# A change to a kernel

A Trainium2 kernel in raw Bass. Each change is traced through the code before it is run; then its result is given, and at the end why.

## The inputs

The reference program's inputs, by name, type and shape:

~~~text
x: float32 [12500, 64]
src: int32 [200000]
dst: int32 [200000]
edge_attr_16: float32 [200000, 16]
edge_attr_32: float32 [200000, 32]
edge_weight: float32 [200000]
L1_gnn_u: float32 [16, 1]
L1_gnn_W1: float32 [97, 128]
L1_gnn_b1: float32 [128]
L1_gnn_W2: float32 [128, 64]
L1_gnn_b2: float32 [64]
L2_gnn_W1: float32 [64, 64]
L2_gnn_b1: float32 [64]
L2_gnn_W2: float32 [64, 64]
L2_gnn_b2: float32 [64]
L3_gnn_W_node: float32 [64, 64]
L3_gnn_W_edge: float32 [16, 4]
L3_gnn_attn_src: float32 [4, 16]
L3_gnn_attn_dst: float32 [4, 16]
L3_gnn_ln_gamma: float32 [64]
L3_gnn_ln_beta: float32 [64]
~~~

## The kernel

This version passes the check below. Parts that the changes do not touch are left out, as marked.

~~~python
import concourse.bass as bass
from concourse import mybir
from contextlib import ExitStack
P = 128
N_NODES, N_EDGES, D = 12500, 200000, 64
KN = -(-N_NODES // P)
NP = KN * P
J = 16
Q = 4
NB = -(-N_EDGES // (P * 2 * J))
L = NB * 2 * J
R = 4
NBLK = 2 * NB
CHUNKS = tuple((c, min(c + P, L)) for c in range(0, L, P))
TURNS, REST = NBLK // R, NBLK % R
EP = P * L
E32, E16, HEADS, HID = 32, 16, 4, 128
HD = D // HEADS
LOW = 128
HIGH = NP // LOW
TW = D + E32 + 1
W01 = D + 2 * E32
W3 = D + HEADS
W3S = D + 2 * HEADS
HS = HD + 1
# ... lines 26 to 33 left out
ADDED = {
    "state": 2 * NB, "stored0": 16 * NB, "stored1": 16 * NB,
# ... lines 36 to 39 left out
    "onehots": 2 * NB, "onehots_used": 2 * NB, "flag": 1, "flagrow": 1, "chain": (J - 1) * NBLK,
# ... lines 41 to 45 left out
ORDER.update(dict.fromkeys(("onehots", "onehots_used"), ("dst", "src")))
ORDER.update(dict.fromkeys(("flag", "flagrow"), ("dst", "src")))
# ... lines 48 to 56 left out
    c0, c1 = PARTS[part]
# ... lines 58 to 72 left out
class Steps:
# ... lines 74 to 77 left out
    def done(self, ins):
        ins.then_inc(self.sem, 1)
# ... lines 80 to 83 left out
def bc(ap, n):
    return ap.rearrange("p (a o) -> p a o", o=1).to_broadcast([ap.shape[0], ap.shape[1], n])
def bf(ap, n):
    return ap.rearrange("p (o a) -> p o a", o=1).to_broadcast([ap.shape[0], n, ap.shape[1]])
def program(nc, a, out):
    with ExitStack() as ctx:
# ... lines 90 to 98 left out
        adst_at_start = dram("adst_at_start", (EP, HEADS))
# ... lines 100 to 102 left out
        states = {g: dram(f"states_{g}", (EP + 1, w)) for g, w in
                  (("src", W01), ("c1", D), ("c2", D), ("at", W3S))}
        table = {"c1": dram("table_c1", (NP, D)), "c2": dram("table_c2", (NP, D)),
                 "at": dram("table_at", (NP, W3))}
        adst_table = dram("adst_table", (NP, HEADS))
        bound = {(o, w): dram(f"{w}_{o}", (HIGH, LOW)) for o in ("src", "dst") for w in ("start", "end")}
        x = sb("x", [P, KN * D])
        hrows = sb("hrows", [P, KN * W3])
        arena_a = sb("arena_a", [P, KN * W01])
# ... lines 112 to 114 left out
        digits = {(o, w): sb(f"{w}_{o}", [P, L + J], bf16) for o in ("src", "dst") for w in ("hi", "lo")}
        same_dst = sb("same_dst", [P, L])
        decay = sb("decay", [P, L])
        src_i = decay[:, :].bitcast(i32)
# ... lines 119 to 126 left out
        conv_rows = hrows[:, KN * HEADS:KN * HEADS + KN * D]
        before = sb("before", [P, P])
        after = sb("after", [P, P])
# ... lines 130 to 134 left out
        nstart = {o: sb(f"nstart_{o}", [P, KN]) for o in ("src", "dst")}
        nend = {o: sb(f"nend_{o}", [P, KN]) for o in ("src", "dst")}
        has = {o: sb(f"has_{o}", [P, KN]) for o in ("src", "dst")}
        end_i = {o: sb(f"end_i_{o}", [P, KN], i32) for o in ("src", "dst")}
# ... lines 139 to 142 left out
        flagrow = {o: sb(f"flagrow_{o}", [P, P]) for o in ("src", "dst")}
# ... lines 144 to 153 left out
        first_end = {o: sb(f"first_end_{o}", [P, 1]) for o in ("src", "dst")}
        fix_from = {o: sb(f"fix_from_{o}", [P, 1], i32) for o in ("src", "dst")}
        fix_to = {o: sb(f"fix_to_{o}", [P, 1], i32) for o in ("src", "dst")}
        fix_tmp = sb("fix_tmp", [P, 2])
        fix_rows = sb("fix_rows", [P, W01])
        fix_exp = sb("fix_exp", [P, 2 * HEADS])
# ... lines 160 to 167 left out
        wc = {"c1": sb("wc1", [D, D]), "c2": sb("wc2", [D, D]), "at": sb("wnode", [D, D])}
        bc1 = sb("bc1", [D, 1])
        bc2 = sb("bc2", [P, D])
        wedge = sb("wedge", [P, J // 2 * HEADS])
# ... lines 172 to 176 left out
        first_adst = sb("first_adst", [P, HEADS])
# ... lines 178 to 181 left out
        sel_blk = sb("sel_blk", [P, 2, J])
        def carve(tensor, parts, dt=f32):
            at, got = 0, {}
            for name, size in parts:
                got[name] = tensor[:, at:at + size]
                at += size
# ... lines 188 to 201 stand in the diff
                                ("ids0", J * P), ("ids1", J * P), ("hi_t1", J * P)])
        ranking = carve(hrows, [("snap0", J * LOW), ("snap1", J * LOW), ("hi_t0", J * P)])
        ids_in = [early[f"ids{h}"] for h in range(2)]
        hi_t = [ranking["hi_t0"][0:HIGH, :], early["hi_t1"][0:HIGH, :]]
        snap = [ranking[f"snap{h}"][0:HIGH, :] for h in range(2)]
        parts_sb, bases = snap
# ... lines 208 to 212 left out
        xb = [early[f"xb{h}"].rearrange("p (j f) -> p j f", f=D) for h in range(2)]
        iota_hi = early["ih"].bitcast(bf16).rearrange("p (n t) -> p n t", t=Q)
        iota_lo = early["il"].bitcast(bf16).rearrange("p (n t) -> p n t", t=Q)
        def in_groups(table):
            return table.rearrange("p (g n) t -> p g n t", g=1).to_broadcast([P, J // Q, table.shape[1], Q])
        def spread(digit, n):
            return digit.rearrange("p (g o t) -> p g o t", o=1, t=Q).to_broadcast([P, J // Q, n, Q])
        def one(onehot, k):
            return onehot[:, k // Q, :, k % Q]
        late = carve(hrows, [(f"tb{h}", J * TW) for h in range(R)])
        tb = [late[f"tb{h}"].rearrange("p (j f) -> p j f", f=TW) for h in range(R)]
        late = carve(arena_a, [("st0", J * W01), ("st1", J * W01), *((f"g{r}", J * W3) for r in range(R)),
                               ("a16_0", J * E16), ("a16_1", J * E16), ("a16t0", J * E16), ("a16t1", J * E16),
                               ("sc0", J * HEADS), ("sc1", J * HEADS), ("lk", HEADS * (J + 1)),
                               ("fw", HEADS * (J + 1)), ("mx", HEADS * (J + 1)), ("df", HEADS * (J + 1)),
                               ("ex", HEADS * (J + 1)), ("msk0", HEADS * (J + 1) + 1),
                               ("msk1", HEADS * (J + 1) + 1), ("tmp", W3)])
# ... lines 230 to 236 stand in the diff
        hist4 = [bank[q][0:HIGH, :] for q in range(J // Q)]
        hist = [hist4[k // Q][:, k % Q * LOW:(k % Q + 1) * LOW] for k in range(J)]
        p_cnt = [bank[J // Q + q] for q in range(J // Q)]
        p_small = bank[7]
        p_turned = [bank[1 + h][:, 0:J * E16] for h in range(2)]
        p_score = [bank[3 + h][:, 0:J * HEADS] for h in range(2)]
        S = {}
        def s(name):
            if name not in S:
                S[name] = sem(name)
            return S[name]
        mrep = chunk_max_t[:, 0:W3S]
        work = carve(arena_b, [("t0", GT * P), ("t1", GT * P), ("r0", GT * P), ("r1", GT * P),
                               ("y", PK * D), ("s", PK * D), ("adst", KN * HEADS), ("e", PK * HEADS)])
        block = ctx.enter_context(nc.Block())
        def by_head(rows3):
            return rows3[:, :, 0:W3].rearrange("p k (c d) -> p k c d", d=HS)
        def slots(name):
            return late[name].rearrange("p (c j) -> p c j", j=J + 1)
# ... lines 256 to 262 left out
        def _(sp):
            src_v = a["src"].rearrange("(p l) -> p l", p=P)
            dst_v = a["dst"].rearrange("(p l) -> p l", p=P)
# ... lines 266 to 269 left out
            sp.dma_start(decay[:, :], a["w"].rearrange("(p l) -> p l", p=P)).then_inc(s("w_loaded"), 16)
# ... lines 271 to 277 left out
            sp.dma_start(rows_of(adst_at_start, HEADS).rearrange("p (n z) -> p n z", n=7),
                         bf(zeros[:, 0:L * HEADS // 7], 7)).then_inc(s("zeroed"), 16)
            for g, rows_g in states.items():
# ... lines 281 to 283 left out
            def rep(v):
                return v.rearrange("(o n) -> o n", o=1).to_broadcast([P, v.shape[0]])
# ... lines 286 to 291 left out
            sp.dma_start(u0[:, :], a["u"][0:1, :].to_broadcast([HID, 1])).then_inc(wl, 16)
# ... lines 293 to 300 left out
            for j in range(J // 2):
                sp.dma_start(wedge[j * E16:(j + 1) * E16, j * HEADS:(j + 1) * HEADS], a["W_edge"])\
# ... lines 303 to 309 left out
            for to, held in ((ids_rows, ids_turned), (hi_rows, hi_turned)):
                sp.dma_start(to[0:whole, :].rearrange("(c t) p -> t c p", t=P),
                             held[:, 0:whole].rearrange("t (c p) -> t c p", p=P)).then_inc(s("ids_out"), 16)
                sp.dma_start(to[whole:L, :], held[0:rest, whole:whole + P]).then_inc(s("ids_out"), 16)
            for n, o in enumerate(("dst", "src")):
# ... lines 315 to 325 left out
            def to_all(rows_t, n, parts):
                return rows_t[n * J:(n + 1) * J, :].rearrange("(o t) p -> o (t p)", o=1).to_broadcast([parts, J * P])
            def load_a32(n):
                if n >= R:
                    sp.wait_ge(*scattered(n))
                sp.dma_start(rows[n % R][:, :, D:D + E32], a32_v[:, n * J:(n + 1) * J, :])\
                  .then_inc(s(f"a32_in{n % R}"), 16)
            for n in range(NBLK):
# ... lines 334 to 344 left out
            load_a32(NBLK - 1)
            for n in range(NBLK, NBLK + R):
# ... lines 347 to 355 left out
            def body(i, blocks=R, more=True):
                for h in range(blocks):
                    if more:
                        if later(i) or h >= 2:
                            sp.wait_ge(s("state"), i * R + h - 1)
# ... lines 361 to 363 left out
            def write_src(b, h):
                sp.wait_ge(s("state"), b + 1)
# ... lines 366 to 377 left out
            def write(i, h, g, w):
                sp.wait_ge(s("state"), upto(g, "state") + i * 2 + h + 1)
# ... lines 380 to 386 left out
            for g, w in (("c1", D), ("c2", D), ("at", W3S)):
                tw = W3 if g == "at" else D
# ... lines 389 to 395 left out
                if g == "at":
# ... lines 397 to 399 left out
                    sp.dma_start(arena_b[:, 0:L * HEADS], rows_of(adst_at_start, HEADS))\
# ... lines 401 to 404 left out
                if g == "at":
                    for n in range(3):
                        load_a16(n)
                    for n in range(NBLK):
                        write(n // 2, n % 2, g, w)
                        if n + 3 < NBLK:
# ... lines 411 to 421 left out
        def _(pool):
# ... lines 423 to 436 left out
            def first_ends(o, ids):
                pool.indirect_dma_start(out=first_end[o][:, :], out_offset=None,
                                        in_=bound[o, "end"].rearrange("h (l o) -> (h l) o", o=1),
                                        in_offset=AT(ap=ids, axis=0)).then_inc(s(f"first_end_{o}"), 16)
            first_ends("dst", dst_i[:, 1:2])
            for n in range(NBLK):
# ... lines 443 to 449 stand in the diff
                        .then_inc(s(f"scattered{r}"), 16)
            def node_states(g, w, o):
                for h in range(2):
                    pool.wait_ge(s(f"stored{h}"), upto(g, f"stored{h}") + 16 * NB)
                pool.indirect_dma_start(out=fix_rows[:, 0:w], out_offset=None, in_=states[g],
                                        in_offset=AT(ap=fix_from[o][:, 0:1], axis=0)).then_inc(s("fix_in"), 16)
# ... lines 456 to 472 left out
            for g, w in (("c1", D), ("c2", D), ("at", W3)):
                if g == "at":
                    for p in range(len(PARTS)):
                        pool.wait_ge(s("table"), upto("at", "table") + p + 1)
                        for k in range(*columns(p)):
                            pool.indirect_dma_start(out=adst_at_start, out_offset=AT(ap=start_i[:, k:k + 1], axis=0),
                                                    in_=work["adst"][:, k * HEADS:(k + 1) * HEADS], in_offset=None,
# ... lines 480 to 487 left out
                for n in range(NBLK):
                    if n >= R:
                        pool.wait_ge(s("state"), upto(g, "state") + n - R + 1)
# ... lines 491 to 495 left out
                node_states(g, W3S if g == "at" else D, "dst")
# ... lines 497 to 502 left out
        def turned_act(act, g, p, i):
            n, rows_in, q = groups(p)[i][1], (3 * E32 if g == "mlp" else D), (FIRST[g, p] + i) % 2
            act.wait_ge(s("turned"), FIRST[g, p] + i + 1)
            to, got = work[f"t{q}"][0:rows_in, 0:n * P], bank[1 + q][0:rows_in, 0:n * P]
            if g == "c2":
                ins = act.activation(to, got, ACT.Relu, bias=bc1[:, 0:1])
            else:
                ins = act.activation(to, got, ACT.Copy)
            ins.then_inc(s("group_t"), 1)
# ... lines 512 to 519 left out
        def attention_act(act):
            def mask_of(n):
                act.activation(msk[n % 2][:, 0:HEADS * (J + 1)].rearrange("p (c j) -> p c j", j=J + 1)[:, :, 1:J + 1],
                               bf(same_dst[:, n * J:(n + 1) * J], HEADS), ACT.Copy).then_inc(s("at_mask"), 1)
            def edges_turned(n):
# ... lines 525 to 527 left out
                act.activation(a16t[n % 2], p_turned[n % 2], ACT.Copy).then_inc(s("edges_t"), 1)
# ... lines 529 to 531 left out
            for n in range(NBLK):
                if n + 1 < NBLK:
# ... lines 534 to 538 left out
                act.activation(late["ex"], late["df"], ACT.Exp).then_inc(s("at_exp"), 1)
                g3 = gb[n % R].rearrange("p (j w) -> p j w", w=W3)
                act.activation(by_head(g3)[:, :, :, HD], slots("df")[:, :, 1:J + 1].rearrange("p c j -> p j c"),
                               ACT.Exp).then_inc(s("at_exp"), 1)
            act.wait_ge(s("at_chunk_args"), 1)
            act.activation(chunk_t1[0:W3S, :], chunk_t1[0:W3S, :], ACT.Exp).then_inc(s("at_chunk_exp"), 1)
            act.activation(chunk_t2[0:W3S, :], chunk_t2[0:W3S, :], ACT.Exp).then_inc(s("at_chunk_exp"), 1)
# ... lines 546 to 548 left out
        def _(act):
            for c, (t0, t1) in enumerate(CHUNKS):
                w = t1 - t0
                act.wait_ge(s("ids_spread"), 2 * c + 1)
                act.activation(ids_turned[0:w, c * P:(c + 1) * P], bank[1 + c % 3][0:w, 0:P], ACT.Copy)\
                    .then_inc(s("ids_copied"), 1)
                act.wait_ge(s("ids_spread"), 2 * c + 2)
                act.activation(hi_turned[0:w, c * P:(c + 1) * P], bank[4 + c % 3][0:w, 0:P], ACT.Copy)\
                    .then_inc(s("ids_copied"), 1)
            act.wait_ge(s("w_loaded"), 16)
            act.activation(decay[:, :], decay[:, :], ACT.Exp, scale=-1.0).then_inc(s("decay_ready"), 1)
            def snapped(n):
                act.wait_ge(s("hist_added"), n + 1)
                for q in range(J // Q):
                    ins = act.activation(snap[n % 2][:, q * Q * LOW:(q + 1) * Q * LOW], hist4[q], ACT.Copy)
                ins.then_inc(s("snap_ready"), 1)
            snapped(0)
            for n in range(NBLK):
                if n + 1 < NBLK:
                    snapped(n + 1)
                if n >= R:
                    act.wait_ge(*scattered(n))
                for k in range(J):
# ... lines 572 to 579 stand in the diff
            for g, p in DENSE:
                if g == "mlp":
                    for i in range(len(groups(p))):
                        turned_act(act, g, p, i)
                        if i == 1:
                            if p:
                                rstd(act, p - 1)
# ... lines 587 to 597 left out
        def _(pe):
            for n, o in enumerate(("dst", "src")):
                if n == 0:
                    pe.wait_ge(s("consts"), 1)
                    pe.wait_ge(s("ids_ready"), 1)
                    for c, (t0, t1) in enumerate(CHUNKS):
# ... lines 604 to 607 left out
                        pe.matmul(bank[4 + c % 3][0:t1 - t0, 0:P], digits["src", "hi"][:, t0:t1], ident_b[:, :],
# ... lines 609 to 612 left out
                streams = 1 if o == "dst" else J
                if o == "dst":
                    pe.matmul(hist[0], zero_b[:, 0:HIGH], zero_b[:, 0:LOW], start=True, stop=False)
                else:
                    for q in range(J // Q):
                        pe.matmul(hist4[q], zero_b[:, 0:HIGH], bf(zero_b[:, 0:LOW], Q), start=True, stop=False)
                def body(i):
                    for h in range(2):
                        pe.wait_ge(s("onehots"), upto(o, "onehots") + i * 2 + h + 1)
                        for k in range(J):
                            last = pe.matmul(hist[k % streams], one(oh_hi[h], k), one(oh_lo[h], k), start=False, stop=False)
                        last.then_inc(s("onehots_used"), 1)
                turns(pe, body)
                if o == "dst":
                    last = pe.matmul(hist[0], zero_b[:, 0:HIGH], zero_b[:, 0:LOW], start=False, stop=True)
                else:
                    for q in range(J // Q):
                        last = pe.matmul(hist4[q], zero_b[:, 0:HIGH], bf(zero_b[:, 0:LOW], Q), start=False, stop=True)
                last.then_inc(s("hist_ready"), 1)
# ... lines 632 to 634 left out
                if o == "dst":
# ... lines 636 to 639 left out
            for q in range(J // Q):
                last = pe.matmul(hist4[q], ident[0:HIGH, 0:HIGH], bases[:, q * Q * LOW:(q + 1) * Q * LOW], start=True,
                                 stop=True)
            last.then_inc(s("hist_added"), 1)
            for n in range(NBLK):
                h = n % 2
                pe.wait_ge(s("tile_onehots"), n + 1)
                pe.wait_ge(s("snap_ready"), n + 1)
                for k in range(J):
                    last = pe.matmul(hist[k], one(oh_hi[h], k), one(oh_lo[h], k), start=False, stop=True,
                                     skip_group_check=True)
                last.then_inc(s("hist_added"), 1)
# ... lines 652 to 658 stand in the diff
                                         start=True, stop=True)
                    last.then_inc(s("counted"), 1)
            def flagrow_src():
                pe.wait_ge(s("flag"), upto("src", "flag") + 1)
                pe.matmul(p_small[:, 128:256], ones[:, :], diag[:, :], start=True, stop=True)\
                  .then_inc(s("flagrow"), 1)
# ... lines 665 to 683 left out
            def turn_group(g, p, i):
# ... lines 685 to 688 left out
                for t in range(n):
                    rows_in = source(g, c0 + t)
                    last = pe.matmul(bank[1 + q][0:rows_in.shape[1], t * P:(t + 1) * P], rows_in, ident[:, :],
                                     start=True, stop=True, is_transpose=True)
                last.then_inc(s("turned"), 1)
            def dense(g, p):
# ... lines 695 to 697 left out
                for i, (c0, n) in enumerate(groups(p)):
# ... lines 699 to 712 left out
                    for t in range(n):
                        last = pe.matmul(bank[5 + at % 2][:, t * D:(t + 1) * D], turned[:, t * P:(t + 1) * P], w[:, :],
                                         start=True, stop=True)
                    last.then_inc(s("prod"), 1)
# ... lines 717 to 727 left out
            half = J // 2 * E16
            def turn_edges(n):
# ... lines 730 to 733 left out
                for m in range(2):
                    last = pe.matmul(p_turned[h][:, m * P:(m + 1) * P], a16[h][:, m * half:(m + 1) * half], ident[:, :],
                                     start=True, stop=True, is_transpose=True)
                last.then_inc(s("edges_turned"), 1)
            pe.wait_ge(s("at_begun"), 1)
            pe.wait_ge(s("wedge_in"), 16 * (J // 2))
            for n in range(NBLK):
# ... lines 741 to 744 left out
                for m in range(2):
                    last = pe.matmul(p_score[n % 2][:, m * J // 2 * HEADS:(m + 1) * J // 2 * HEADS],
                                     a16t[n % 2][:, m * P:(m + 1) * P], wedge[:, :], start=True, stop=True)
                last.then_inc(s("edges_scored"), 1)
            carries("at", W3S)
        @block.vector
        def _(v):
            chain = [0]
            def link(ins):
                chain[0] += 1
                ins.then_inc(s("v_chain"), 1)
                v.wait_ge(s("v_chain"), chain[0])
# ... lines 757 to 768 left out
            link(v.tensor_copy(iota_lo, bc(iota[:, 0:LOW], Q)))
            link(v.tensor_scalar(iota_hi, bc(iota[:, 0:HIGH], Q), float(LOW), None, ALU.mult))
# ... lines 771 to 777 left out
            for o, ids in (("dst", dst_i[:, 1:L + 1]), ("src", src_in)):
                link(v.tensor_scalar(t_i, ids, LOW - 1, None, ALU.bitwise_and))
                link(v.tensor_copy(digits[o, "lo"][:, 0:L], t_i))
                link(v.tensor_scalar(t_i, ids, -LOW, None, ALU.bitwise_and))
                link(v.tensor_copy(digits[o, "hi"][:, 0:L], t_i))
                for w in ("hi", "lo"):
                    link(v.memset(digits[o, w][:, L:L + J], 0.0))
# ... lines 785 to 787 left out
            link(v.tensor_tensor(same_dst[:, :], dst_i[:, 1:L + 1], dst_i[:, 0:L], ALU.is_equal))
# ... lines 789 to 806 left out
            def of_dst():
                link(v.tensor_tensor(degree[:, :], nend["dst"][:, :], nstart["dst"][:, :], ALU.subtract))
                link(v.tensor_scalar(degree[:, :], degree[:, :], 1.0, None, ALU.add))
                tell("degree_ready")
                link(v.tensor_scalar(tmpk[:, :], has["dst"][:, :], -NOWHERE, NOWHERE, ALU.mult, ALU.add))
                link(v.tensor_tensor(tmpk[:, :], tmpk[:, :], nstart["dst"][:, :], ALU.add))
# ... lines 813 to 815 left out
                link(v.tensor_tensor(flag[:, :], flag[:, :], same_dst[:, 0:1], ALU.mult))
# ... lines 817 to 819 left out
                v.wait_ge(s("flagrow"), upto("dst", "flagrow") + 1)
                link(v.tensor_copy(flagrow["dst"][:, :], p_small[:, 128:256]))
            for n, o in enumerate(("dst", "src")):
                def body(i):
                    for h in range(2):
# ... lines 825 to 829 left out
                        v.tensor_tensor(oh_hi[h], in_groups(iota_hi), spread(digits[o, "hi"][:, at], HIGH), ALU.is_equal)
                        v.tensor_tensor(oh_lo[h], in_groups(iota_lo), spread(digits[o, "lo"][:, at], LOW), ALU.is_equal)\
# ... lines 832 to 836 left out
                if o == "dst":
                    link(v.tensor_copy(hist_sb[:, :], hist[0]))
                else:
                    for q in range(J // Q):
                        link(v.tensor_copy(parts_sb[:, q * Q * LOW:(q + 1) * Q * LOW], hist4[q]))
# ... lines 842 to 858 left out
                if o == "dst":
                    of_dst()
            def onehots_of(n):
                h, at = n % 2, slice(n * J, (n + 1) * J)
                v.tensor_tensor(oh_hi[h], in_groups(iota_hi), spread(digits["src", "hi"][:, at], HIGH), ALU.is_equal)
                v.tensor_tensor(oh_lo[h], in_groups(iota_lo), spread(digits["src", "lo"][:, at], LOW), ALU.is_equal)\
# ... lines 865 to 874 left out
            def stage_a(n, q):
                h = n % 2
                for k in range(q * Q, (q + 1) * Q):
                    t = n * J + k
                    old = xb[h][:, k - 1, :] if k else xb[1 - h][:, J - 1, :] if n else first_row[:, :]
                    if t:
                        v.wait_ge(s("v_tiles"), t)
                    v.scalar_tensor_tensor(out=xb[h][:, k, :], in0=old, scalar=same_dst[:, t:t + 1],
                                           in1=xs[h][:, k, :], op0=ALU.mult, op1=ALU.add).then_inc(s("v_tiles"), 1)
                    rank = v.scalar_tensor_tensor(out=junk[t % 2], in0=ids_in[h][:, k * P:(k + 1) * P],
                                                  scalar=src_f[:, t:t + 1], in1=before[:, :],
                                                  op0=ALU.is_equal, op1=ALU.mult, accum_out=rank_blk[:, h, k:k + 1])
                if q == J // Q - 1:
# ... lines 888 to 902 stand in the diff
                v.tensor_tensor(idx_blk[r][:, :], rank_blk[:, h, :], sel_blk[:, h, :], ALU.add)\
                    .then_inc(s("rows_ready"), 1)
            for n in range(NBLK + 1):
                if n < NBLK:
# ... lines 907 to 913 stand in the diff
                        stage_a(n, q)
                    if n:
                        stage_b(n - 1, q)
                if n:
                    positions(n - 1)
                if n + 1 < NBLK:
# ... lines 920 to 923 left out
            fix_index("dst", same_dst[:, 0:1])
# ... lines 925 to 930 left out
            WS = D + E32
# ... lines 932 to 935 left out
            def caps(h, step):
                if step == 0:
# ... lines 938 to 940 left out
            for ins in same_src(0, edge_ends[:, 0:1]):
                link(ins)
            link(caps(0, 0))
            link(caps(0, 1))
            def body(i, blocks=R):
                c2.turn(i)
                for h in range(blocks):
# ... lines 948 to 951 left out
                    if later(i) or h:
                        v.wait_ge(s("state"), i * R + h)
                    for k in range(J):
                        new = st[q][:, k * W01:(k + 1) * W01]
                        if k:
                            old = st[q][:, (k - 1) * W01:k * W01]
                        elif not later(i) and h == 0:
                            old = chunk_end[:, :]
                        else:
                            old = st[1 - q][:, (J - 1) * W01:J * W01]
# ... lines 962 to 971 left out
                        xk = c2.done(v.scalar_tensor_tensor(out=new[:, 0:WS], in0=old[:, 0:WS],
# ... lines 973 to 976 left out
                        ins = v.scalar_tensor_tensor(out=new[:, WS:W01], in0=old[:, WS:W01],
                                                     scalar=cap_blk[:, q, k:k + 1],
                                                     in1=tb[h][:, k, D:WS], op0=ALU.min, op1=ALU.max)
                        if k < J - 1:
                            mk = c2.done(ins)
                        else:
                            ins.then_inc(s("state"), 1)
# ... lines 984 to 986 left out
            def chunk_ends(g, w):
                v.wait_ge(s("state"), upto(g, "state") + NB * 2)
# ... lines 989 to 999 left out
            link(v.tensor_copy(flagrow["src"][:, :], p_small[:, 128:256]))
# ... lines 1001 to 1031 left out
            def layer_norm(p, y3, z3):
                c0, c1 = columns(p)
                s3 = local("s", p)
# ... lines 1035 to 1038 left out
                link(v.tensor_tensor(s3, z3, z3, ALU.mult))
                link(v.tensor_reduce(var, s3, AX.X, ALU.add))
# ... lines 1041 to 1050 left out
            link(v.tensor_tensor(tmpk[:, :], nend["src"][:, :], nstart["src"][:, :], ALU.subtract))
# ... lines 1052 to 1069 left out
            def in_heads(c0, n, prod):
                to = hrows[:, c0 * W3:(c0 + n) * W3].rearrange("p (t c) -> p t c", c=W3)
                return v.tensor_copy(by_head(to)[:, :, :, 0:HD], prod.rearrange("p (t c d) -> p t c d", c=HEADS, d=HD))
# ... lines 1073 to 1087 left out
                if p:
                    after_mlp(p - 1)
                layer_norm(p, part(x, p), part(x, p))
                take("mlp", p, add_x(p))
                if p:
                    take("c1", p - 1, by_dinv)
                    tell("table")
# ... lines 1095 to 1100 stand in the diff
                for n in range(NBLK):
                    h, r = n % 2, n % R
                    if n >= 2:
                        v.wait_ge(s(f"stored{h}"), upto(g, f"stored{h}") + 16 * (n // 2))
                    if n:
                        v.wait_ge(s("state"), upto(g, "state") + n)
                    v.wait_ge(s(f"gathered{r}"), upto(g, f"gathered{r}") + (n // R + 1) * (16 * J))
                    for k in range(J):
                        if k:
                            old = st[h][:, (k - 1) * D:k * D]
                            v.wait_ge(s("chain"), chained)
                        elif n == 0:
                            old = chunk_end[:, 0:D]
                        else:
                            old = st[1 - h][:, (J - 1) * D:J * D]
                        e = n * J + k
                        ins = v.scalar_tensor_tensor(out=st[h][:, k * D:(k + 1) * D], in0=old,
                                                     scalar=same_dst[:, e:e + 1],
                                                     in1=gb[r][:, k * D:(k + 1) * D], op0=ALU.mult, op1=ALU.add)
                        if k < J - 1:
                            ins.then_inc(s("chain"), 1)
                            chained += 1
                        else:
                            ins.then_inc(s("state"), 1)
                assert chained == upto(g, "chain") + ADDED["chain"]
                chunk_ends(g, D)
                tell("chunk_end")
                v.wait_ge(s("end_t"), upto(g, "end_t") + 1)
                link(v.tensor_tensor_scan(chunk_in_t[0:D, 1:P + 1], flagrow["dst"][0:D, :], p_small[0:D, 0:P], 0.0,
                                          ALU.mult, ALU.add))
                tell("carry_t")
                v.wait_ge(s("carry"), upto(g, "carry") + 1)
                link(v.tensor_copy(chunk_in[:, 0:D], p_small[:, 384:384 + D]))
                v.wait_ge(s("fix_in"), upto(g, "fix_in") + 16)
                link(v.tensor_tensor(fix_rows[:, 0:D], fix_rows[:, 0:D], chunk_in[:, 0:D], ALU.add))
                tell("fixed")
            def conv_nodes(g, p):
                nodes_in(g, p)
# ... lines 1139 to 1147 stand in the diff
                conv_nodes("c1", p)
                tell("rows_made")
                take("c2", p, by_dinv)
                tell("table")
            conv("c2")
            v.wait_ge(s("table_out"), upto("at", "table_out"))
            for p in range(len(PARTS)):
# ... lines 1155 to 1161 left out
                rows3 = part(hrows, p, W3)
                pr = local("s", p)
                pr4 = pr.rearrange("p k (c d) -> p k c d", d=HD)
                for wv, to in ((asrc_w, by_head(rows3)[:, :, :, HD]), (adst_w, part(work["adst"], p, HEADS))):
                    wv_all = wv[:, :].rearrange("p (o c d) -> p o c d", o=1, c=HEADS).to_broadcast(pr4.shape)
                    link(v.tensor_tensor(pr4, by_head(rows3)[:, :, :, 0:HD], wv_all, ALU.mult))
                    link(v.tensor_reduce(to, pr4, AX.X, ALU.add))
# ... lines 1169 to 1171 left out
            adst = arena_b[:, 0:L * HEADS]
            adst_h = adst.rearrange("p (l c) -> p c l", c=HEADS)
            for hd in range(HEADS):
                link(v.tensor_tensor_scan(adst_h[:, hd, :], same_dst[:, :], adst_h[:, hd, :],
                                          first_adst[:, hd:hd + 1], ALU.mult, ALU.add))
            link(v.memset(late["mx"], 0.0))
# ... lines 1178 to 1181 left out
            lk, mx, df = slots("lk"), slots("mx"), slots("df")
            of_edges = [slots(w)[:, :, 1:J + 1].rearrange("p c j -> p j c") for w in ("lk", "mx", "ex")]
            lk_e, mx_e, ex_e = of_edges
            slot_count = HEADS * (J + 1)
            def score_step(n, step):
                h, r = n % 2, n % R
                sc3 = late[f"sc{h}"].rearrange("p (j c) -> p j c", c=HEADS)
                g3 = gb[r].rearrange("p (j w) -> p j w", w=W3)
                if step == 0:
                    v.wait_ge(s("edges_scored"), n + 1)
                    v.tensor_tensor(late[f"sc{h}"], p_score[h], adst[:, n * J * HEADS:(n + 1) * J * HEADS], ALU.add)\
                        .then_inc(s("scores_read"), 1)
                elif step == 1:
                    v.tensor_copy(lk[:, :, 0:1], mx[:, :, J:J + 1]).then_inc(s("score"), 1)
                elif step == 2:
                    v.wait_ge(s("scores_read"), n + 1)
                    v.wait_ge(s(f"gathered{r}"), upto("at", f"gathered{r}") + (n // R + 1) * (16 * J))
                    v.tensor_tensor(sc3, sc3, by_head(g3)[:, :, :, HD], ALU.add).then_inc(s("score"), 1)
                elif step == 3:
                    v.wait_ge(s("score"), n * 5 + 2)
                    v.scalar_tensor_tensor(out=lk_e, in0=sc3, scalar=0.2, in1=sc3, op0=ALU.mult, op1=ALU.max)\
                        .then_inc(s("score"), 1)
                elif step == 4:
                    v.wait_ge(s("score"), n * 5 + 3)
                    v.wait_ge(s("at_mask"), n + 1)
                    v.tensor_tensor_scan(late["fw"], msk[h][:, 0:slot_count], late["lk"], 0.0, ALU.mult, ALU.max)\
                        .then_inc(s("score"), 1)
                elif step == 5:
                    v.wait_ge(s("score"), n * 5 + 4)
                    v.tensor_tensor_scan(late["mx"][:, ::-1], msk[h][:, 1:slot_count + 1][:, ::-1],
                                         late["fw"][:, ::-1], 0.0, ALU.mult, ALU.max).then_inc(s("score"), 1)
                elif step == 6:
                    v.wait_ge(s("score"), n * 5 + 5)
# ... lines 1215 to 1266 stand in the diff
            tell("chunk_end")
            v.wait_ge(s("end_t"), upto("at", "end_t") + 2)
            fr = flagrow["dst"][0:W3S, :]
            pm, psum_t = p_small[0:W3S, 256:384], p_small[0:W3S, 0:P]
            mo = chunk_max_t[0:W3S, :]
            t1, t2 = chunk_t1[0:W3S, :], chunk_t2[0:W3S, :]
# ... lines 1273 to 1281 left out
            link(v.tensor_tensor_scan(chunk_in_t[0:W3S, 1:P + 1], t1, t2, 0.0, ALU.mult, ALU.add))
            tell("carry_t")
            v.wait_ge(s("carry"), upto("at", "carry") + 2)
            link(v.tensor_copy(chunk_in[:, 0:W3], p_small[:, 384:384 + W3]))
            link(v.tensor_copy(chunk_in[:, W3:W3S], p_small[:, W3:W3S]))
            v.wait_ge(s("fix_in"), upto("at", "fix_in") + 16)
            e_state, e_carry = fix_exp[:, 0:HEADS], fix_exp[:, HEADS:2 * HEADS]
            link(v.tensor_tensor(chunk_end[:, 0:HEADS], fix_rows[:, W3:W3S], chunk_in[:, W3:W3S], ALU.max))
            link(v.tensor_tensor(e_state, fix_rows[:, W3:W3S], chunk_end[:, 0:HEADS], ALU.subtract))
            link(v.tensor_tensor(e_carry, chunk_in[:, W3:W3S], chunk_end[:, 0:HEADS], ALU.subtract))
            tell("at_fix_args")
            v.wait_ge(s("at_fix_exp"), 1)
            for t, e in ((fix_rows, e_state), (chunk_in, e_carry)):
                sums = t[:, 0:W3].rearrange("p (c d) -> p c d", d=HS)
                link(v.tensor_tensor(sums, sums, bc(e, HS), ALU.mult))
            link(v.tensor_tensor(fix_rows[:, 0:W3], fix_rows[:, 0:W3], chunk_in[:, 0:W3], ALU.add))
            tell("fixed")
            for p in range(len(PARTS)):
                nodes_in("at", p)
                got, y, xp = gathered(W3S, p), local("y", p), part(x, p)
                inv = local("e", p, HEADS)
                link(v.tensor_scalar(inv, by_head(got)[:, :, :, HD], 1e-8, None, ALU.add))
                link(v.reciprocal(inv, inv))
                sums = by_head(got)[:, :, :, 0:HD]
                inv4 = inv.rearrange("p k (c o) -> p k c o", o=1).to_broadcast(sums.shape)
                link(v.tensor_tensor(sums, sums, inv4, ALU.mult))
                link(v.tensor_tensor(y.rearrange("p k (c d) -> p k c d", d=HD), sums,
                                     by_head(part(hrows, p, W3))[:, :, :, 0:HD], ALU.add))
# ... lines 1310 to 1315 left out
_NAMES = {
    "x": "x", "src": "src", "dst": "dst", "a16": "edge_attr_16", "a32": "edge_attr_32", "w": "edge_weight",
# ... lines 1318 to 1322 left out
def kernel(**inputs):
# ... lines 1324 to 1328 left out
    for short, name in _NAMES.items():
        v = np.asarray(inputs[name])
        rows_padded = {"x": NP, "src": EP, "dst": EP, "a16": EP, "a32": EP, "w": EP}.get(short)
        if rows_padded:
            full = np.full((rows_padded,) + v.shape[1:], N_NODES if short in ("src", "dst") else 0, v.dtype)
# ... lines 1334 to 1342 left out
~~~

## The check

Each version is built for the chip and then run in the instruction-level simulator with its race detector on. The run must end, and the outputs must be finite and agree with the reference within bounds. A version can fail by a data race, a semaphore race, a deadlock, NaN or inf, wrong values, a read of memory that it has not written, or a refusal by the build. The simulator fills memory that was never written with NaN and refuses most reads of bytes that still belong to an earlier tile. The race detector takes semaphore waits and drains, with what follows from them, as order. Queue order serves between TensorE's matmuls and transposes, except in the row-tile case below; on another engine it does not order a compute instruction's write after an earlier compute instruction's read, whatever the distance. It also counts as data races, when nothing orders them, two engines on one PSUM bank and 32-partition quadrant, reads included; two matmuls from different row tiles of one tiling mode into one bank and quadrant; and two Pool instructions in which different Q7 cores both read or both write the same 16 partitions, the cores being counted from each operand's start partition. A wait on an engine's compute instruction covers its earlier compute instructions. Most reads of SBUF or PSUM bytes last written under another tensor's name are refused, padding included.

## Change 1, to the kernel above

~~~diff
--- before.py
+++ after.py
@@ -188,14 +188,14 @@
             assert at <= tensor.shape[1], at
             return got
         cut = carve(arena_b, [("onehot", 2 * J * (LOW + HIGH) // 2), *((f"rows{r}", J * TW) for r in range(R)),
-                              ("junk", 2 * P), ("hi0", J * P // 2), ("hi1", J * P // 2)])
+                              ("junk", (2 + Q) * P // 2), ("hi0", J * P // 2), ("hi1", J * P // 2)])
         oh = cut["onehot"].bitcast(bf16)
         oh_hi = [oh[:, h * J * (LOW + HIGH):][:, :J * HIGH].rearrange("p (g n t) -> p g n t", n=HIGH, t=Q)
                  for h in range(2)]
         oh_lo = [oh[:, h * J * (LOW + HIGH) + J * HIGH:][:, :J * LOW].rearrange("p (g n t) -> p g n t", n=LOW, t=Q)
                  for h in range(2)]
         rows = [cut[f"rows{r}"].rearrange("p (j f) -> p j f", f=TW) for r in range(R)]
-        junk = [cut["junk"].bitcast(bf16)[:, q * P:(q + 1) * P] for q in range(4)]
+        junk = [cut["junk"].bitcast(bf16)[:, q * P:(q + 1) * P] for q in range(2 + Q)]
         hi_in = [cut[f"hi{h}"].bitcast(bf16)[0:HIGH, :] for h in range(2)]
         early = carve(arena_a, [("zeros", J * D), ("ih", Q * HIGH // 2), ("il", Q * LOW // 2),
                                 ("xs0", J * D), ("xs1", J * D), ("xb0", J * D), ("xb1", J * D),
@@ -230,7 +230,8 @@
         st = [late[f"st{h}"] for h in range(2)]
         gb = [late[f"g{r}"] for r in range(R)]
         msk = [late[f"msk{h}"] for h in range(2)]
-        half_same = digits["dst", "hi"][:, :].bitcast(f32)[:, 0:NBLK * J // 2].rearrange("p (n k) -> p n k", k=J // 2)
+        run = {2 ** level: digits[o, w][:, :].bitcast(f32)[:, 0:NBLK * J // 2].rearrange("p (n k) -> p n k", k=J // 2)
+               for level, (o, w) in ((1, ("dst", "hi")), (2, ("dst", "lo")), (3, ("src", "hi")))}
         a16 = [late[f"a16_{h}"] for h in range(2)]
         a16t = [late[f"a16t{h}"] for h in range(2)]
         bank = [ps(f"bank{n}", [P, 512]) for n in range(8)]
@@ -443,7 +444,7 @@
                 r = n % R
                 pool.wait_ge(s("rows_ready"), n + 1)
                 pool.wait_ge(s(f"a32_in{r}"), (n // R + 1) * 16)
-                pool.wait_ge(s("scaled"), (n + 1) * J)
+                pool.wait_ge(s("scaled"), n + 1)
                 for k in range(J):
                     pool.indirect_dma_start(out=by_src, out_offset=AT(ap=idx_blk[r][:, k:k + 1], axis=0),
                                             in_=rows[r][:, k, :], in_offset=None)\
@@ -572,8 +573,8 @@
                     t = n * J + k
                     if k % Q == 0:
                         act.wait_ge(s("v_tiles"), t + Q)
-                    act.activation(rows[n % R][:, k, 0:D], xb[n % 2][:, k, :], ACT.Copy, scale=decay[:, t:t + 1])\
-                       .then_inc(s("scaled"), 1)
+                    ins = act.activation(rows[n % R][:, k, 0:D], xb[n % 2][:, k, :], ACT.Copy, scale=decay[:, t:t + 1])
+                ins.then_inc(s("scaled"), 1)
             act.wait_ge(s("degree_ready"), 1)
             act.activation(dinv[:, :], degree[:, :], ACT.Sqrt).then_inc(s("dinv_root"), 1)
             act.wait_ge(s("b1_ready"), 1)
@@ -652,7 +653,7 @@
                 pe.wait_ge(s("hi_t_ready"), n + 1)
                 for q in range(J // Q):
                     if n:
-                        pe.wait_ge(s("selected"), (n - 1) * J + (q + 1) * Q)
+                        pe.wait_ge(s("selected"), (n - 1) * (J // Q) + q + 1)
                     for k in range(q * Q, (q + 1) * Q):
                         at = slice(k * P, (k + 1) * P)
                         last = pe.matmul(p_cnt[q][:, k % Q * P:(k % Q + 1) * P], hi_t[h][:, at], snap[h][:, at],
@@ -888,15 +889,17 @@
                     rank.then_inc(s("ranked"), 1)
             def stage_b(n, q):
                 v.wait_ge(s("counted"), n * (J // Q) + q + 1)
-                h = n % 2
+                h, group = n % 2, n * (J // Q) + q
+                if group:
+                    v.wait_ge(s("selected"), group)
                 for k in range(q * Q, (q + 1) * Q):
-                    v.scalar_tensor_tensor(out=junk[2 + k % 2], in0=p_cnt[q][:, k % Q * P:(k % Q + 1) * P],
-                                           scalar=1.0, in1=one(oh_lo[h], k), op0=ALU.mult, op1=ALU.mult,
-                                           accum_out=sel_blk[:, h, k:k + 1]).then_inc(s("selected"), 1)
-                    if k % 2:
-                        v.wait_ge(s("selected"), n * J + k + 1)
+                    chosen = v.scalar_tensor_tensor(out=junk[2 + k % Q], in0=p_cnt[q][:, k % Q * P:(k % Q + 1) * P],
+                                                    scalar=1.0, in1=one(oh_lo[h], k), op0=ALU.mult, op1=ALU.mult,
+                                                    accum_out=sel_blk[:, h, k:k + 1])
+                chosen.then_inc(s("selected"), 1)
             def positions(n):
                 h, r, at = n % 2, n % R, slice(n * J, (n + 1) * J)
+                v.wait_ge(s("selected"), (n + 1) * (J // Q))
                 if n >= R:
                     v.wait_ge(*scattered(n))
                 v.tensor_copy(rows[r][:, :, TW - 1:TW], bc(src_f[:, at], 1))
@@ -907,7 +910,7 @@
                     v.wait_ge(s(f"xs_in{n % 2}"), (n // 2 + 1) * 16)
                     v.wait_ge(s(f"ids_in{n % 2}"), (n // 2 + 1) * 16)
                     if n >= 2:
-                        v.wait_ge(s("scaled"), (n - 1) * J)
+                        v.wait_ge(s("scaled"), n - 1)
                         v.wait_ge(s("rows_ready"), n - 1)
                 for q in range(J // Q):
                     if n < NBLK:
@@ -1095,6 +1098,33 @@
             after_mlp(len(PARTS) - 1)
             take("c1", len(PARTS) - 1, by_dinv)
             tell("table")
+            joins = [0]
+            def sums_of(n, raw, carried, made, scored=None):
+                def join(k, old, scalar, first):
+                    return v.scalar_tensor_tensor(out=made[:, k, :], in0=old, scalar=scalar, in1=raw[:, k, :] if first else made[:, k, :],
+                                                  op0=ALU.mult, op1=ALU.add)
+                def joined(ins):
+                    joins[0] += 1
+                    ins.then_inc(s("joined"), 1)
+                e = n * J
+                joined(join(0, carried, same_dst[:, e:e + 1], True))
+                for k in range(3, J, 2):
+                    join(k, raw[:, k - 1, :], same_dst[:, e + k:e + k + 1], True)
+                if scored:
+                    score_step(scored, 1)
+                v.wait_ge(s("joined"), joins[0])
+                joined(join(1, made[:, 0, :], same_dst[:, e + 1:e + 2], True))
+                if scored:
+                    score_step(scored, 2)
+                for span, product in run.items():
+                    v.wait_ge(s("joined"), joins[0])
+                    for k in range(J):
+                        if k // span % 2:
+                            last = join(k, made[:, k // span * span - 1, :],
+                                        product[:, n, k // (2 * span) * span + k % span:][:, 0:1], k % span == 0)
+                    if 2 * span < J:
+                        joined(last)
+                last.then_inc(s("state"), 1)
             def conv(g):
                 link(v.memset(chunk_end[:, :], 0.0))
                 chained = upto(g, "chain")
@@ -1139,9 +1169,13 @@
                 rows3 = part(conv_rows, p)
                 link(v.tensor_tensor(rows3, gathered(D, p), rows3, ALU.add))
                 link(v.tensor_tensor(rows3, rows3, per_node(dinv, p, D), ALU.mult))
-            link(v.tensor_copy(half_same, same_dst[:, :].rearrange("p (n k) -> p n k", k=J)[:, :, J // 2:J]))
-            for k in range(1, J // 2):
-                link(v.tensor_tensor(half_same[:, :, k], half_same[:, :, k], half_same[:, :, k - 1], ALU.mult))
+            for span, product in run.items():
+                uppers = same_dst[:, :].rearrange("p (m two k) -> p m two k", two=2, k=span)[:, :, 1, :]
+                to = product.rearrange("p n (m k) -> p (n m) k", k=span)
+                link(v.tensor_copy(to, uppers))
+                for k in range(1, span):
+                    link(v.tensor_tensor(to[:, :, k], to[:, :, k], to[:, :, k - 1], ALU.mult))
+            conv("c1")
             conv("c1")
             v.wait_ge(s("table_out"), upto("c2", "table_out"))
             for p in range(len(PARTS)):
@@ -1215,52 +1249,31 @@
                     v.tensor_tensor(late["df"], late["lk"], late["mx"], ALU.subtract).then_inc(s("at_args"), 1)
             for step in range(7):
                 score_step(0, step)
-            half = J // 2
             for n in range(NBLK):
                 h, r = n % 2, n % R
                 g3 = gb[r].rearrange("p (j w) -> p j w", w=W3)
                 s3 = st[h][:, 0:J * W3S].rearrange("p (j w) -> p j w", w=W3S)
+                ahead = n + 1 < NBLK
                 if n >= 2:
                     v.wait_ge(s(f"stored{h}"), upto("at", f"stored{h}") + 16 * (n // 2))
-                v.tensor_copy(s3[:, :, W3:W3S], mx_e).then_inc(s("max_kept"), 1)
+                v.tensor_copy(s3[:, :, W3:W3S], mx_e)
                 v.wait_ge(s("at_exp"), n * 2 + 2)
-                hview = by_head(g3)[:, :, :, 0:HD]
-                v.tensor_tensor(hview, hview, ex_e.rearrange("p j (c o) -> p j c o", o=1)
-                                .to_broadcast([P, J, HEADS, HD]), ALU.mult).then_inc(s("weighed"), 1)
                 carried = chunk_end[:, 0:W3] if n == 0 else st[1 - h][:, (J - 1) * W3S:(J - 1) * W3S + W3]
                 if n:
                     v.wait_ge(s("state"), upto("at", "state") + n)
                 v.tensor_tensor(late["tmp"].rearrange("p (c d) -> p c d", d=HS),
                                 carried.rearrange("p (c d) -> p c d", d=HS),
-                                slots("ex")[:, :, 0:1].to_broadcast([P, HEADS, HS]), ALU.mult).then_inc(s("weighed"), 1)
-                v.wait_ge(s("max_kept"), n + 1)
-                v.wait_ge(s("weighed"), n * 2 + 1)
-                for k in range(half):
-                    e = n * J + half + k
-                    if k:
-                        if k > 1:
-                            v.wait_ge(s("second_half"), n * (half - 1) + k - 1)
-                        v.scalar_tensor_tensor(out=s3[:, half + k, 0:W3], in0=(s3 if k > 1 else g3)[:, half + k - 1, 0:W3],
-                                               scalar=same_dst[:, e:e + 1], in1=g3[:, half + k, :],
-                                               op0=ALU.mult, op1=ALU.add).then_inc(s("second_half"), 1)
-                    if n + 1 < NBLK:
-                        score_step(n + 1, k)
-                    e = n * J + k
-                    if k:
-                        v.wait_ge(s("first_half"), n * half + k)
-                    else:
-                        v.wait_ge(s("weighed"), n * 2 + 2)
-                    v.scalar_tensor_tensor(out=s3[:, k, 0:W3], in0=s3[:, k - 1, 0:W3] if k else late["tmp"],
-                                           scalar=same_dst[:, e:e + 1], in1=g3[:, k, :],
-                                           op0=ALU.mult, op1=ALU.add).then_inc(s("first_half"), 1)
-                v.wait_ge(s("second_half"), (n + 1) * (half - 1))
-                v.wait_ge(s("first_half"), (n + 1) * half)
-                for k in range(half):
-                    ins = v.scalar_tensor_tensor(out=s3[:, half + k, 0:W3], in0=s3[:, half - 1, 0:W3],
-                                                 scalar=half_same[:, n, k:k + 1],
-                                                 in1=s3[:, half + k, 0:W3] if k else g3[:, half, :],
-                                                 op0=ALU.mult, op1=ALU.add)
-                ins.then_inc(s("state"), 1)
+                                slots("ex")[:, :, 0:1].to_broadcast([P, HEADS, HS]), ALU.mult)
+                hview = by_head(g3)[:, :, :, 0:HD]
+                v.tensor_tensor(hview, hview, ex_e.rearrange("p j (c o) -> p j c o", o=1)
+                                .to_broadcast([P, J, HEADS, HD]), ALU.mult).then_inc(s("weighed"), 1)
+                if ahead:
+                    score_step(n + 1, 0)
+                v.wait_ge(s("weighed"), n + 1)
+                sums_of(n, g3, late["tmp"], s3[:, :, 0:W3], n + 1 if ahead else None)
+                if ahead:
+                    for step in range(3, 7):
+                        score_step(n + 1, step)
             chunk_ends("at", W3S)
             link(v.tensor_copy(mrep[:, 0:W3].rearrange("p (c d) -> p c d", d=HS), bc(chunk_end[:, W3:W3S], HS)))
             link(v.tensor_copy(mrep[:, W3:W3S], chunk_end[:, W3:W3S]))
~~~

### Trace

1. The diff, hunk by hunk:
 - Carve of `arena_b`: `junk` grows from 256 to `(2 + Q) * P // 2` = 384 words and is cut into 6 bf16 slices.
 - `half_same` becomes `run`, views at spans 2, 4 and 8 on `digits` dst-hi, dst-lo and src-hi.
 - Pool's `scaled` wait goes from `(n + 1) * J` to `n + 1`, and ScalarE increments once per block.
 - PE's `selected` wait counts groups.
 - `stage_b` increments `selected` once per 4 columns, uses 4 junk slices and waits for the previous group. `positions` gains a wait.
 - Vector's `scaled` wait becomes `n - 1`.
 - `sums_of` is added, with semaphore `joined`.
 - The span products replace the `half_same` build, and a line `conv("c1")` is added above the existing `conv("c1")`.
 - The attention loop uses `sums_of`. `max_kept`, `first_half` and `second_half` go, and `weighed` counts once per block.

2. Sizes. NB = 49, L = 1568, NBLK = 98, KN = 98, HIGH = 98. The `cut` carve totals 3616 + 6208 + 384 + 2048 = 12256 words, 128 above before. The width of `arena_b` is on a left-out line, so the assert cannot be evaluated; the growth is 512 bytes. The six junk slices fill 768 bf16 = 384 words exactly.

3. `scaled`. ScalarE increments after k = 15 of block n, giving n + 1. Pool waits for n + 1, and a wait on an engine's compute instruction covers its earlier compute instructions. Vector at n = 2 waits for 1, so block 0 has been scaled before `xb[0]` is reused. At n = 97 it waits for 96, which covers block 95. These counts agree.

4. `selected`. Can a junk slice be overwritten unordered? Group g waits for `selected` >= g, which covers every earlier selection, and within a group `junk[2 + k % Q]` gives four different slices. PE at n = 1, q = 0 waits for 1, the group that read `p_cnt[0]` in block 0. At n = 97, q = 3 it waits for 96*4 + 4 = 388, the end of block 96. `positions(n)` waits for 4(n + 1), covering `sel_blk`, and `stage_a(n)`, issued earlier, covering `rank_blk`. Closed.

5. `run`. Each digits tensor viewed as f32 has (1568 + 16)/2 = 792 words, and 784 are used. For span 8, `uppers` is [P, 98, 8]; the destination has 98*8 words. For span 2, `(m two k)` gives m = 392, and `to` is [P, 392, 2]. The products are chained through `link`. The last printed readers of src-hi digits are the one-hots of ranking, on Vector itself, followed by linked instructions; PE's earlier reads for `hi_turned` precede the ids that ranking consumes. Closed.

6. `sums_of` by hand. Span 1: made[0] = carried*same + raw[0]; made[3], made[5], ..., made[15] join raw pairs; made[1] follows after a wait. Span 2: k = 2, 3, 6, 7, 10, 11, 14, 15; k = 2 reads made[1] and raw[2], and k = 3 reads made[1] and made[3]. The product index at k = 6 is 6//4*2 + 0 = 2, which is the third word of the block, as built. Span 4: k = 4..7 read made[3]; k = 4 takes raw[4] since it has no earlier value. Span 8: k = 8..15 read made[7]. Every slot is written and the sums are right. Between levels the wait on `joins[0]` covers all earlier joins. The last level increments `state` alone.

7. Removed waits in attention. Is the read of `late["tmp"]` ordered after its write? `tmp` is issued before `hview`, whose `weighed` increment is waited for at n + 1, which covers it. The write of `tmp` in the next block follows the `state` wait, which covers join 0. The `mx_e` copy precedes step 5 of the next score, which comes after waits on later Vector instructions. Step 1 reads `mx`, and step 5 overwrites it only after `score` waits. `max_kept` and the half counters have no remaining printed waiter. Closed.

8. `conv("c1")` now stands twice in succession. Is that harmless? The first call runs with `chained = upto("c1", "chain")`. It increments `chain` 15 * 98 = 1470 times and `state` 98 times, and finishes after `v.wait_ge(s("fix_in"), ...)` and `tell("fixed")`. The second call sets `chained = upto(g, "chain")` again, the same starting number C. The closing assert compares that local count, so it passes again and does not stop the build.

9. Second call, n = 0, k = 0: the gathered wait is already met, and the instruction writes `st[0][:, 0:64]` and increments `chain` from C + 1470 to C + 1471. Then `chained` becomes C + 1. At k = 1 the code does `v.wait_ge(s("chain"), chained)`, a wait for C + 1. The semaphore has been at or above that since the first call's first block, so the wait says nothing about the k = 0 instruction just issued. The next `scalar_tensor_tensor` reads `old = st[h][:, 0:D]`, which k = 0 is writing. The Trainium skill's VectorE page states that the DRAIN does not make a same-engine read-after-write safe and that a semaphore is needed. No other wait stands between the two. The same holds at k = 15, at n = 50 and at n = 97, where every target lies at or below C + 1470.

10. Could the second call be stopped earlier? Its `stored`, `state`, `gathered`, `end_t`, `carry` and `fix_in` targets are all those of the first call, so all are met. The store DMAs of the first call are complete, because Pool gathers `fix_in` only after both `stored` counts and Vector waited for `fix_in`. No deadlock comes before step 9.

11. Further harm. The second `link(v.tensor_tensor(fix_rows[:, 0:D], ...))` adds the carry again, while the Pool's use of `fix_rows` after the first `fixed` is on left-out lines. `state` is then 98 ahead of `upto("c2", "state")`, so SP's `write` in c2 and Pool's wait before reusing `gb[r]` pass before Vector has done the matching block. Those are also data races. The gathered buffers hold only the last four blocks during the second pass, so its state values are wrong too, but that comes after.

12. Weighing. The span scheme, the coarser counters and the junk slices hold. The doubled `conv("c1")` makes every chain wait of its second run stale, and this is certain on every schedule. The first thing met is the unordered read of `st[0]` at k = 1. Wrong values and the advanced `state` follow later. The forecast is a data race.

Verdict before the run: it fails with a data race (chance of passing: 3 in 100).

### Result

The version failed with a data race.

~~~text
RaceCondition: Single-core race (core 0)
READ(arena_a) without proper synchronization with prior op WRITE(arena_a) which is DVE instruction #10941, but this READ is only synchronized with DVE instructions through #10940.
Prior Instruction I-45539 : DVE TensorScalarPtr wait:S[gathered0]>=256 out=[dt.float32@arena_a_set:[[12544, 128], [1, 64]]] in=[dt.float32@chunk_end_set:[[128, 128], [1, 64]], dt.float32@same_dst_set:[[1568, 128], [1, 1]], dt.float32@arena_a_set+4096:[[12544, 128], [1, 64]]] op0=AluOpType.mult reverse0=False op1=AluOpType.add reverse1=False apply_transpose=False is_tensor_scalar_addr=False is_scalar_tensor_tensor=True is_tensor_tensor_scan=False negate_second_output=False  update:S[chain]++1
Current Instruction I-45541 : DVE TensorScalarPtr wait:S[chain]>=1 out=[dt.float32@arena_a_set+64:[[12544, 128], [1, 64]]] in=[dt.float32@arena_a_set:[[12544, 128], [1, 64]], dt.float32@same_dst_set+1:[[1568, 128], [1, 1]], dt.float32@arena_a_set+4160:[[12544, 128], [1, 64]]] op0=AluOpType.mult reverse0=False op1=AluOpType.add reverse1=False apply_transpose=False is_tensor_scalar_addr=False is_scalar_tensor_tensor=True is_tensor_tensor_scan=False negate_second_output=False  update:S[chain]++1
~~~

## Trying a fix

Steps 8 and 9 found it. DVE #10941 (I-45539) is the second run's k = 0 write of `st[0]`. I-45541 reads it at k = 1 behind `S[chain]>=1`, met since the first run. The repair must drop the added `conv("c1")`, as every other counter is budgeted for one run.

~~~diff
--- before.py
+++ after.py
@@ -1177,5 +1177,4 @@
                     link(v.tensor_tensor(to[:, :, k], to[:, :, k], to[:, :, k - 1], ALU.mult))
             conv("c1")
-            conv("c1")
             v.wait_ge(s("table_out"), upto("c2", "table_out"))
             for p in range(len(PARTS)):
~~~

With one call, each `chain` target is the count of the link just issued, and `state` and the other counters match `upto` again. The span products stay ahead of it. The run reached simulation, so the carve of `arena_b` fits. The risk is a fault hidden in attention, which this run did not reach: the `joined` levels, or left-out ScalarE waits that rest on the removed order. Steps 6 and 7 hold on recount, so the risk is small. Chance of passing: 93 in 100.

The patched version passed the check.

The run confirms that the one-line deletion cures the fault. It adds no order and gives up no part of the change's aim, and the attention loop passed too; the patched version was not run on a chip. "every other counter is budgeted for one run" is too wide: `link` counts `v_chain` as it issues, with no base from `upto`. The forecast's "left-out ScalarE waits" was a guess.

## Why change 1 failed

The rule that decides the case comes from the check: a read-after-write between two Vector instructions needs a semaphore wait or a drain, and queue position does not supply it; the Trainium skill's VectorE page likewise says that the DRAIN after each op does not make such a pair safe. In a single call the target equals the increments issued so far, so only the write just issued can meet it; that protected these lines before the change. The page measured stale reads between consecutive Vector instructions of other forms, so a chip could be harmed too; this pair was not tried on one.

The trace in hindsight. The forecast was right. Step 9 decided it, and steps 8 and 10 support it: the start value repeats, and nothing stops the second call earlier. Step 8's 15 * 98 = 1470 recounts correctly, as do step 2's 12256 words and step 4's 388.

Step 2 left the width of `arena_b` open and step 5 rested partly on unprinted readers; the patched version's pass settles both for the simulator, along with the grouping in steps 3, 4, 6 and 7. Step 11's later faults, `state` 98 ahead for c2 and the doubled carry, were not reached in the failing run. They come from the second call alone, so the patched version does not have them.

To carry over. When a change moves or repeats a call that computes its wait targets from fixed bases, count the semaphore across both calls: a second run finds every target already met, and an assert on a count local to the call will not notice.
